# A change to a kernel

A Trainium2 kernel in raw Bass. Each change is traced through the code before it is run; then its result is given, and at the end why.

## The inputs

From the reference program:

~~~python
kernel_name = 'mk_perceiver_d4_seqx_r4_9ec9ea'
~~~

The reference program's inputs, by name, type and shape:

~~~text
x: float32 [16, 64, 256]
ctx_1024: float32 [16, 1601, 256]
mask_Bx1xSxS2_ff0: float32 [16, 1, 64, 1601]
mask_Bx1x1xS2_if1: int32 [16, 1, 1, 1601]
L0_xattn_Wq: float32 [256, 256]
L0_xattn_bq: float32 [256]
L0_xattn_Wk: float32 [256, 256]
L0_xattn_bk: float32 [256]
L0_xattn_Wv: float32 [256, 256]
L0_xattn_bv: float32 [256]
L0_xattn_Wo: float32 [256, 256]
L0_xattn_bo: float32 [256]
L0_attn_w_in: float32 [768, 256]
L0_attn_w_out: float32 [256, 256]
L0_ffn_w_gate: float32 [768, 256]
L0_ffn_w_up: float32 [768, 256]
L0_ffn_w_down: float32 [256, 768]
L1_xattn_Wq: float32 [256, 256]
L1_xattn_bq: float32 [256]
L1_xattn_Wk: float32 [256, 256]
L1_xattn_bk: float32 [256]
L1_xattn_Wv: float32 [256, 256]
L1_xattn_bv: float32 [256]
L1_xattn_Wo: float32 [256, 256]
L1_xattn_bo: float32 [256]
L1_attn_Wq: float32 [256, 256]
L1_attn_bq: float32 [256]
L1_attn_Wk: float32 [256, 64]
L1_attn_bk: float32 [64]
L1_attn_Wv: float32 [256, 64]
L1_attn_bv: float32 [64]
L1_attn_Wo: float32 [256, 256]
L1_attn_bo: float32 [256]
L1_ffn_wf: float32 [256, 256]
L1_ffn_uf: float32 [256, 256]
L1_ffn_bf: float32 [256]
L1_ffn_wi: float32 [256, 256]
L1_ffn_ui: float32 [256, 256]
L1_ffn_bi: float32 [256]
L1_ffn_wc: float32 [256, 256]
L1_ffn_uc: float32 [256, 256]
L1_ffn_bc: float32 [256]
L1_ffn_wo: float32 [256, 256]
L1_ffn_uo: float32 [256, 256]
L1_ffn_bo: float32 [256]
L1_ffn_in_c: float32 [256]
L2_xattn_Wq: float32 [256, 256]
L2_xattn_bq: float32 [256]
L2_xattn_Wk: float32 [256, 256]
L2_xattn_bk: float32 [256]
L2_xattn_Wv: float32 [256, 256]
L2_xattn_bv: float32 [256]
L2_xattn_Wo: float32 [256, 256]
L2_xattn_bo: float32 [256]
L2_attn_Wq: float32 [256, 256]
L2_attn_Wk: float32 [256, 256]
L2_attn_Wv: float32 [256, 256]
L2_attn_Wo: float32 [256, 256]
L2_attn_q_scale: float32 [16]
L2_attn_k_scale: float32 [16]
L2_ffn_centroid: float32 [8, 256]
L2_ffn_Wg: float32 [8, 256, 684]
L2_ffn_bg: float32 [8, 684]
L2_ffn_W1: float32 [8, 256, 684]
L2_ffn_b1: float32 [8, 684]
L2_ffn_W2: float32 [8, 684, 256]
L2_ffn_b2: float32 [8, 256]
L3_xattn_Wq: float32 [256, 256]
L3_xattn_bq: float32 [256]
L3_xattn_Wk: float32 [256, 256]
L3_xattn_bk: float32 [256]
L3_xattn_Wv: float32 [256, 256]
L3_xattn_bv: float32 [256]
L3_xattn_Wp: float32 [256, 256]
L3_xattn_bp: float32 [256]
L3_attn_W_dq: float32 [128, 256]
L3_attn_W_uq: float32 [256, 128]
L3_attn_W_dkv: float32 [128, 256]
L3_attn_W_uk: float32 [256, 128]
L3_attn_W_uv: float32 [256, 128]
L3_attn_W_o: float32 [256, 256]
L3_ffn_router_w: float32 [8, 256]
L3_ffn_w1: float32 [8, 512, 256]
L3_ffn_b1: float32 [8, 512]
L3_ffn_w2: float32 [8, 256, 512]
L3_ffn_b2: float32 [8, 256]
~~~

## The kernel

This version passes the check below. Parts that the changes do not touch are left out, as marked.

~~~python
from contextlib import ExitStack
import numpy as np
import concourse.bass as bass
from concourse import mybir
from concourse.alu_op_type import AluOpType as ALU
F32 = mybir.dt.float32
F32R = mybir.dt.float32r
I32 = mybir.dt.int32
ACT = mybir.ActivationFunctionType
AX = mybir.AxisListType.X
RMAX = bass.bass_isa.ReduceOp.max
P = 128
B, S, D, H = 16, 64, 256, 16
HD = D // H
C = D // P
T = B * S // P
NT = B * S
# ... lines 18 to 24 left out
E_MOE, TOPK = 8, 2
BLOCK = 2 * P
BLOCKS = TOPK * NT // BLOCK + E_MOE - 1
# ... lines 28 to 35 left out
CONSTS = [('ident', 128), ('pairblk', 32), ('pairmask', 2), ('cosine', 64), ('sine', 64), ('before', 64)]
class Kernel:
    def __init__(self, nc, dram):
        self.nc, self.dram = nc, dram
        self.sems, self.counts, self.spare, self.nm = {}, {}, [], 0
        self.ps = nc.alloc_psum_tensor("ps", [P, 8, 512], F32)
        self.X = nc.alloc_sbuf_tensor("X", [P, T, D], F32)
        self.XNT = nc.alloc_sbuf_tensor("XNT", [P, C, NT], F32)
        self.cols = nc.alloc_sbuf_tensor("cols", [P, 2 * len(BIAS_COLS)], F32)
        self.cst = {n: nc.alloc_sbuf_tensor(f"c_{n}", [P, w], F32) for n, w in CONSTS}
# ... lines 46 to 49 left out
        for name in ('raw_in0', 'raw_in1', 'sent0', 'sent1', *(f'back{t}' for t in range(T))):
            self.sems[name] = nc.alloc_semaphore("gather_" + name)
        for L in (2, 3):
            for n in ('sorted', 'done'):
                dram[f'{n}{L}'] = nc.dram_tensor(f"{n}{L}", (BLOCKS * BLOCK, D), F32).ap()
# ... lines 55 to 71 left out
    def at(self, name, n):
        return self[name], self.begun.get(name, 0) + n
# ... lines 74 to 81 left out
def load_state(k):
    nc, st = k.nc, Stage(k)
    def sp():
        sp = nc.sync
        for name, w in CONSTS:
            sp.dma_start(k.cst[name][:], k.dram[f"c_{name}"]).then_inc(st['const'], 16)
        sp.dma_start(k.cols[:], k.dram["bias_cols"]).then_inc(st['const'], 16)
        sp.dma_start(k.X[:], k.dram["x"].rearrange("(t p) d -> p t d", p=P)).then_inc(st['x_in'], 16)
        sp.wait_ge(*st.at('const', 16 * len(CONSTS) + 16))
        sp.wait_ge(*st.at('x_in', 16))
    def dve():
        v = nc.vector
        v.wait_ge(*st.at('x_in', 16))
        for t in range(T):
            v.bn_stats(k.stats[:, t, :], k.X[:, t, :])
# ... lines 97 to 99 left out
def store_state(k):
    nc, st = k.nc, Stage(k)
    nc.all_engine_barrier()
    nc.sync.dma_start(k.dram["out"].rearrange("(t p) d -> p t d", p=P), k.X[:]).then_inc(st['x_out'], 16)
    nc.sync.wait_ge(*st.at('x_out', 16))
def layernorm_dve(k, st, xn):
# ... lines 106 to 113 left out
    for t in range(T):
        v.tensor_scalar(xn[:, t, :], k.X[:, t, :], k.mv[:, t, 0:1], k.rstd[:, t:t + 1], ALU.subtract,
                        ALU.mult).then_inc(st['xn'], 1)
    st.made(ln_mv=T, ln_var=1, ln_rstd=1, xn=T)
# ... lines 118 to 121 left out
    st.made(ln_std=1)
def layernorm_act_turned(k, st):
    a = k.nc.scalar
    for tp in range(T // 2):
        a.wait_ge(*st.at('xn_turned', tp + 1))
        a.copy(k.XNT[:, :, tp * 256:(tp + 1) * 256],
               k.ps[:, 6 + tp % 2, :].rearrange("p (c t) -> p c t", c=C)).then_inc(st['xnt'], 1)
    st.made(xnt=T // 2)
def layernorm_pe(k, st, xn):
    pe = k.nc.tensor
    for tp in range(T // 2):
        if tp >= 2:
            pe.wait_ge(*st.at('xnt', tp - 1))
        for u in range(2):
            t = 2 * tp + u
            pe.wait_ge(*st.at('xn', t + 1))
            for c in range(C):
                turned = pe.transpose(k.ps[:, 6 + tp % 2, c * 256 + u * P:c * 256 + (u + 1) * P],
                                      xn[:, t, c * P:(c + 1) * P], k.cst['ident'][:])
        turned.then_inc(st['xn_turned'], 1)
    st.made(xn_turned=T // 2)
# ... lines 143 to 151 left out
    st.made(o_mm=T)
def out_project_dve(k, st):
    v = k.nc.vector
    for t in range(T):
        v.wait_ge(*st.at('o_mm', t + 1))
        v.tensor_tensor(k.X[:, t, :], k.ps[:, t % 4, 0:D], k.X[:, t, :], ALU.add).then_inc(st['x_added'], 1)
        v.wait_ge(*st.at('x_added', t + 1))
        v.bn_stats(k.stats[:, t, :], k.X[:, t, :])
    st.made(x_added=T)
def add_transposed_pe(k, st, src):
    pe = k.nc.tensor
    for tp in range(T // 2):
        for u in range(2):
            t = 2 * tp + u
            for c in range(C):
                turned = pe.transpose(k.ps[:, tp, u * D + c * P:u * D + (c + 1) * P], src[:, c, t * P:(t + 1) * P],
                                      k.cst['ident'][:])
        turned.then_inc(st['o_turned'], 1)
    st.made(o_turned=T // 2)
def add_transposed_dve(k, st):
    v = k.nc.vector
    for tp in range(T // 2):
        xs = k.X[:, 2 * tp:2 * tp + 2, :].rearrange("p t d -> p (t d)")
        v.wait_ge(*st.at('o_turned', tp + 1))
        v.tensor_tensor(xs, k.ps[:, tp, :], xs, ALU.add).then_inc(st['x_pair'], 1)
        v.wait_ge(*st.at('x_pair', tp + 1))
        for u in range(2):
            v.bn_stats(k.stats[:, 2 * tp + u, :], k.X[:, 2 * tp + u, :])
    st.made(x_pair=T // 2)
def add_row_pool(k, st, after):
# ... lines 182 to 184 left out
    g.tensor_tensor(k.X[:], k.X[:], k.row[:].unsqueeze(1).broadcast_to([P, T, D]), ALU.add).then_inc(st['row_added'], 1)
    st.made(row_added=1)
def project_pe(k, st, w, src, banks, mm, out, first=0):
    pe, nin, i = k.nc.tensor, w.shape[1], first
    for m in range(w.shape[2] // P):
        for n in range(NT // 512):
            bank = banks[(i - first) % len(banks)]
            if i - first >= len(banks):
                pe.wait_ge(*st.at(out, i - len(banks) + 1))
            for c in range(nin):
                made = pe.matmul(k.ps[:, bank, :], w[:, c, m * P:(m + 1) * P], src[:, c, n * 512:(n + 1) * 512],
# ... lines 196 to 198 left out
def project_act(k, st, dst, banks, mm, out, bias=None, first=0):
    a, i = k.nc.scalar, first
    for m in range(dst.shape[1]):
        for n in range(NT // 512):
            a.wait_ge(*st.at(mm, i + 1))
            o, s = dst[:, m, n * 512:(n + 1) * 512], k.ps[:, banks[(i - first) % len(banks)], :]
            if bias is None:
                a.copy(o, s).then_inc(st[out], 1)
# ... lines 207 to 209 left out
def project_dve(k, st, dst, banks, mm, out, scale, bias=None, first=0):
# ... lines 211 to 220 left out
        self.st, self.name, self.n = st, name, 0
# ... lines 222 to 235 left out
def cross_attention(k, L, scale, mask=None, wo='Wo', bo='bo'):
    nc, ps, dram, cst = k.nc, k.ps, k.dram, k.cst
    name = f"L{L}_xattn_"
    st = Stage(k)
# ... lines 240 to 257 left out
    both = st.tile("both", [P, P])
# ... lines 259 to 352 left out
    def pe():
        pe = nc.tensor
        free = {}
        def bank(n):
            if n in free:
                pe.wait_ge(*free[n])
        def scores(h, i):
# ... lines 360 to 364 left out
            for m, (qp, kp) in enumerate(PASSES):
                for r in range(ROWS):
                    if m == 0:
                        bank(r)
# ... lines 369 to 373 left out
        def turn(u, i):
            if i == 0:
                pe.wait_ge(*st.at('exp', ROWS * (u + 1)))
            for a, x in enumerate(blocks(i)):
                w = rows_of(x)
                bank(turn_bank(u, i) + a)
                free[turn_bank(u, i) + a] = turned_out(u, i)
                for r in range(ROWS):
                    mm = pe.transpose(ps[0:w, turn_bank(u, i) + a, r * P:(r + 1) * P], prob[u % 2][:, r, x * P:x * P + w],
                                      cst['ident'][:])
            mm.then_inc(st['t_mm'], 1)
        def make_keys(h, i):
# ... lines 386 to 388 left out
            bank(to)
# ... lines 390 to 399 left out
        def make_values(b, n):
# ... lines 401 to 404 left out
            bank(to)
# ... lines 406 to 427 left out
        def spread_denominators(u):
# ... lines 429 to 431 left out
            for r in range(ROWS):
                mm = pe.matmul(ps[32 * r:32 * r + 32, HEADS, 2 * P:3 * P], cst['pairblk'][:], diag[:, r, :], start=True,
# ... lines 434 to 445 left out
        def project_out(t):
# ... lines 447 to 449 left out
            bank(UNIT)
# ... lines 451 to 483 left out
    def turned_copy(copy, sem, u, i):
        w, nb = rows_of(blocks(i)[-1]), len(blocks(i))
        copy(prob_t[0:w, ring(u, i), 0:nb, :], ps[0:w, turn_bank(u, i):turn_bank(u, i) + nb, :]).then_inc(st[sem], 1)
# ... lines 487 to 491 left out
    def values_copy(copy, sem, b, n):
        w, nb = rows_of(blocks(n)[-1]), len(blocks(n))
        copy(vals[b % 2][0:w, 2 * n:2 * n + nb, :],
             ps[0:w, value_bank(b, n), 0:nb * D].rearrange("p (t d) -> p t d", d=D)).then_inc(st[sem], 1)
    def dve():
# ... lines 497 to 502 left out
        def add_out(t):
# ... lines 504 to 506 left out
            v.tensor_tensor(k.X[:, t, :], ps[:, UNIT, 0:D], k.X[:, t, :], ALU.add).then_inc(st['x_added'], 1)
            v.wait_ge(*st.at('x_added', t + 1))
            v.bn_stats(k.stats[:, t, :], k.X[:, t, :])
# ... lines 510 to 562 left out
            v.tensor_tensor(both[:], ps[:, HEADS, g * P:(g + 1) * P], rmask[:], ALU.mult).then_inc(st['both'], 1)
# ... lines 564 to 603 left out
    def act():
# ... lines 605 to 617 left out
        def queries(b):
# ... lines 619 to 624 left out
            for h in range(2):
                a.activation(q_heads[:, :, h * S:(h + 1) * S], qt[:, :, b * S:(b + 1) * S], ACT.Copy,
                             scale=cst['pairmask'][:, h:h + 1]).then_inc(st['q_heads'], 1)
        def weights_high(n, w, raw):
            a.wait_ge(*st.at(n, 16))
            a.copy(w[:, 0], raw).then_inc(st['w_hi'], 1)
        def first_high(i):
            a.wait_ge(*st.at(f'first{i}', 16))
            a.copy(ctx[:, 0, :, columns(i)], first_ctx[:, :, columns(i)]).then_inc(st['ctx_hi'], 1)
# ... lines 634 to 641 left out
        for u, i, attend, score, chunk, pairs in steps():
            b = u // 2 + 1
            if attend and turned_by_act(u, i):
                turned_ready(a, u, i)
                turned_copy(a.copy, 'pt_act', u, i)
# ... lines 647 to 650 left out
            for n in pairs:
                if values_by_act(n):
                    a.wait_ge(*st.at('v_mm', 7 * b + n + 1))
                    values_copy(a.copy, 'v_act', b, n)
# ... lines 655 to 657 left out
    def pool():
# ... lines 659 to 662 left out
        def first_low(i):
            p.wait_ge(*st.at('ctx_hi', i + 1))
            p.tensor_tensor(ctx[:, 1, :, columns(i)], first_ctx[:, :, columns(i)], ctx[:, 0, :, columns(i)].bitcast(F32),
                            ALU.subtract).then_inc(st['ctx_lo'], 1)
# ... lines 667 to 694 left out
        first_low(0)
        weights_low(1, wv, raw_wv)
        for i in range(1, CH):
            first_low(i)
        if mask == 'add':
            mask_row(0)
        for u, i, attend, score, chunk, pairs in steps():
# ... lines 702 to 708 left out
            if i == 4 and attend:
# ... lines 710 to 712 left out
                for r in range(ROWS):
                    p.tensor_tensor(diag[:, r, :], cst['ident'][:], rden[:, r:r + 1].broadcast_to([P, P]),
# ... lines 715 to 727 left out
    st.made(Wk=16, Wv=16, Wq=16, wout=16, row=16, ln_std=1, q_mm=2 * C, q=2 * C, w_hi=2, w_lo=2, padded=1, ctx_hi=CH,
            ctx_own=CH * (B - 1), ctx_lo=CH * B, ctx0=32 * (B - 1), ctx1=32 * (B - 1), k_mm=CH * n, k_lo=CH * n, v_mm=7 * B,
            v_act=4 * B, v_dve=3 * B, q_heads=2 * B, q_hi=B, q_lo=B, s_mm=CH * n, s_out=ROWS * CH * n, nmx=n, exp=ROWS * n,
            rden=n, diag=ROWS * n, t_mm=STEPS * n, pt_act=4 * n, pt_dve=3 * n, pv_mm=STEPS * n, rm_mm=n, rmask=n, both=n,
            heads=n, o_mm=T, x_added=T)
    st.made(**{f'first{i}': 16 for i in range(CH)})
    if mask:
        st.made(mask0=per_mask * B // 2, mask1=per_mask * B // 2, mk=B)
    if mask == 'fill':
        st.made(kf=CH * n, kept=B, k_hi_own=CH * n)
    else:
        st.made(k_hi_act=2 * n, k_hi_dve=2 * n)
# ... lines 740 to 742 left out
def self_attention(k, L, scale, table):
    nc, ps, cst, XNT, dram = k.nc, k.ps, k.cst, k.XNT, k.dram
    name = f"L{L}_attn_"
    st = Stage(k)
# ... lines 747 to 772 left out
    def begin_pool():
        p = nc.gpsimd
        p.memset(vals[:], 0.0).then_inc(st['zeroed'], 1)
        p.tensor_copy(ident_r[:], cst['ident'][:])
# ... lines 777 to 788 left out
        st.made(row=16)
    st.made(zeroed=1, table_parts=len(bias_parts), in_table=16, **{'in_' + n: 16 for n in w})
    if L == 2:
        st.made(in_headsel=16)
# ... lines 793 to 801 left out
        st.made(q_mm=4, q_out=4, k_mm=4, k_out=4)
# ... lines 803 to 828 left out
    def pe():
# ... lines 830 to 861 left out
        def turn(G, i):
# ... lines 863 to 870 left out
            for r in range(ROWS):
                mm = pe.transpose(ps[:, TURN + i % 2, r * P:(r + 1) * P],
                                  pr[G % 2][:, r, UNITS * a + 2 * g:UNITS * a + 2 * g + 2, :].rearrange("p b k -> p (b k)"),
                                  cst['ident'][:])
# ... lines 875 to 889 left out
        def out(G):
# ... lines 891 to 893 left out
            for u in range(2):
# ... lines 895 to 897 left out
                for c in range(C):
                    o = OT[:, c, t * P:(t + 1) * P]
                    if wo is None:
                        mm = pe.transpose(ps[:, TURN + u, c * P:(c + 1) * P], o, cst['ident'][:])
# ... lines 902 to 918 left out
    def dve():
# ... lines 920 to 940 left out
        def add_out(t):
            v.wait_ge(*st.at('o_mm', t + 1))
            v.tensor_tensor(k.X[:, t, :], ps[:, TURN + t % 2, 0:D], k.X[:, t, :], ALU.add).then_inc(st['x_added'], 1)
            v.wait_ge(*st.at('x_added', t + 1))
            v.bn_stats(k.stats[:, t, :], k.X[:, t, :])
# ... lines 946 to 958 left out
    def act():
        a = nc.scalar
        if q_scale != 1.0:
            a.activation(q_masks[:], cst['pairmask'][:], ACT.Copy, scale=q_scale).then_inc(st['q_masks'], 1)
            a.wait_ge(*st.at('q_masks', 1))
        masks = cst['pairmask'] if q_scale == 1.0 else q_masks
# ... lines 965 to 972 left out
        def values_out(n):
# ... lines 974 to 976 left out
            for h in range(2):
                o = vals[:, 2 * n:2 * n + 2, h, :].rearrange("p t (j h d) -> p t j h d", h=2, d=HD)[:, :, :, h, :]
                s = ps[:, TURN + n, :].rearrange("p (t j h d) -> p t j h d", t=2, h=2, d=HD)[:, :, :, h, :]
                a.copy(o, s).then_inc(st['values'], 1)
# ... lines 981 to 991 left out
        for G in range(GROUPS):
            for i in range(4):
# ... lines 994 to 996 left out
                a.copy(pt[i % 2][:], ps[:, TURN + i % 2, :]).then_inc(st['pt'], 1)
# ... lines 998 to 1000 left out
            for bb in range(2):
                o = OT[:, :, 256 * G:256 * G + 256].rearrange("p g (x b q) -> p x g b q", x=2, b=2)[:, :, :, bb, :]
                s = ps[:, OUT + bb, 0:256].rearrange("p (x g q) -> p x g q", x=2, g=C)
                if bv is None:
                    a.copy(o, s).then_inc(st['ot'], 1)
# ... lines 1006 to 1021 left out
        st.made(sv_mm=T // 2)
    if q_scale != 1.0:
        st.made(q_masks=1)
    st.made(q_masked=4 * C, values=T, ss_mm=GROUPS, smax=GROUPS, shifted=2 * GROUPS, sexp=2 * GROUPS,
            total=2 * GROUPS, rtotal=2 * GROUPS, probs=2 * GROUPS, st_mm=4 * GROUPS, pt=4 * GROUPS, so_mm=4 * GROUPS,
            ot=OUTS * GROUPS, o_mm=T, x_added=T)
# ... lines 1028 to 1030 left out
def rotated(k, st, name, w, qt, kt):
    nc, ps, cst = k.nc, k.ps, k.cst
# ... lines 1033 to 1048 left out
    def dve():
        v = nc.vector
        for i, (x, n, m, cols) in enumerate(blocks):
# ... lines 1052 to 1054 left out
            for u, (o, col, by) in enumerate(((x[:, m, cols], 'b' + n, 'cosine'), (swapped[i % 4][:], 'b' + n + 's', 'sine'))):
                v.scalar_tensor_tensor(by_batch(o), by_batch(ps[:, 2 * (i % 4) + u, :]), k.col(name + col)[:, m:m + 1],
                                       cst[by][:].unsqueeze(1).broadcast_to([P, 8, S]), ALU.add, ALU.mult).then_inc(st['rot_parts'], 1)
# ... lines 1058 to 1065 left out
    st.made(rot_mm=8, rot_parts=16, rot_sum=8)
def silu_normed(k, st, name, w, qt, kt, headsel, vals):
    nc, ps = k.nc, k.ps
# ... lines 1069 to 1074 left out
    def pe():
# ... lines 1076 to 1103 left out
        for i in range(len(blocks)):
            pe.wait_ge(*st.at('ratio', 3 + i // 4))
            for u in range(4):
                t = 4 * (i % 2) + u
                mm = pe.matmul(ps[:, i, u * P:(u + 1) * P], wide[:, t, i // 2, :], k.cst['ident'][:], start=True, stop=True)
# ... lines 1109 to 1145 left out
    st.made(silu_mm=12, silu=8, squares=8, norm_mm=1, norm=1, ratio=4, spread=8, by_norm=8)
def latent_projections(k, st, w, qt, kt, scale):
    nc, ps = k.nc, k.ps
# ... lines 1149 to 1175 left out
    def act():
# ... lines 1177 to 1179 left out
        for m in range(C):
            a.wait_ge(*st.at('uq_mm', m + 1))
            a.copy(a_uq[:, m, :], ps[:, m, 0:D]).then_inc(st['uq_out'], 1)
        a.wait_ge(*st.at('uv_mm', 1))
        a.copy(veff[:, 0, :], ps[:, 3, 0:D]).then_inc(st['uv_out'], 1)
        a.wait_ge(*st.at('uk_mm', 1))
        a.copy(keff[:, 0, :], ps[:, 2, 0:D]).then_inc(st['uk_out'], 1)
# ... lines 1187 to 1190 left out
    st.made(uq_mm=C, uq_out=C, uv_mm=1, uv_out=1, uk_mm=1, uk_out=1, lat_mm=2, lat_out=2, ckv_mm=2, ckv_out=2, q_mm=4,
            q_out=4, k_mm=4, k_out=4)
    return veff, ckv
def quantized_ffn(k):
    nc, ps, xq = k.nc, k.ps, k.XNT
# ... lines 1196 to 1198 left out
    st = Stage(k)
# ... lines 1200 to 1214 left out
    use = {what: i for i, what in enumerate(order)}
# ... lines 1216 to 1235 left out
    def pe():
        pe = nc.tensor
        layernorm_pe(k, st, xn)
        def turn(i, n):
# ... lines 1240 to 1242 left out
            for j in range(3):
                if i:
                    pe.wait_ge(*st.at('w_turned', 3 * (i - 1) + j + 1))
                for u, (a, b) in enumerate(blocks[4 * j:4 * j + 4]):
                    mm = pe.transpose(ps[:, j, u * P:(u + 1) * P], w[:, b, a * P:(a + 1) * P], k.cst['ident'][:])
# ... lines 1248 to 1266 left out
    def act():
# ... lines 1268 to 1274 left out
        def turn(i, n):
            flat = turned[n][:].rearrange("p i o -> p (i o)")
            for j in range(3):
                a.wait_ge(*st.at('turn_mm', 3 * i + j + 1))
                a.copy(flat[:, 512 * j:512 * j + 512], ps[:, j, :]).then_inc(st['w_turned'], 1)
# ... lines 1280 to 1310 left out
    def dve():
# ... lines 1312 to 1388 left out
        for t in range(T):
            v.wait_ge(*st.at('o_mm', t + 1))
            v.tensor_tensor(k.X[:, t, :], ps[:, t, 0:D], k.X[:, t, :], ALU.add).then_inc(st['x_added'], 1)
            v.wait_ge(*st.at('x_added', t + 1))
            v.bn_stats(k.stats[:, t, :], k.X[:, t, :])
# ... lines 1394 to 1399 left out
    st.made(weights=48, w_quant=3, turn_mm=9, w_turned=9, up_mm=2 * NF, up_out=2 * NF, gate_mm=2 * NF, gate_out=2 * NF,
            o_mm=T, scaled=len(scaled), quantized=len(quantized), whole=len(whole), sigmoid=NF, gated=NF, hidden=NF, step_big=5,
            step_all=5, step_ready=5, x_added=T)
    nc.all_engine_barrier()
    st.close('w_quant', 'turn_mm', 'w_turned', 'quantized', 'scaled', 'sigmoid', 'gated', 'hidden', 'step_big', 'whole')
def recurrent_ffn(k):
    nc, ps = k.nc, k.ps
    st = Stage(k)
# ... lines 1408 to 1419 left out
    def pe():
# ... lines 1421 to 1426 left out
        def given(t):
            for m in range(C):
                if t >= 2:
                    pe.wait_ge(*st.at('gate_act', 4 * (t - 2) + 2 * m + 2))
                for i, n in ((0, 2), (2, 1)):
                    pe.matmul(ps[:, gate_bank(t, m, i), 0:n * S].rearrange("p (i s) -> p i s", s=S), k.cst['ident'][:],
# ... lines 1433 to 1457 left out
    def act():
# ... lines 1459 to 1471 left out
        a.copy(last[:], ps[:, 0, 0:C * S].rearrange("p (c s) -> p c s", c=C)).then_inc(st['uo_out'], 1)
# ... lines 1473 to 1500 left out
    st.made(pre_mm=16, pre_out=16, cell0=B + 1, cell1=B + 1, gate_mm=4 * B, gate_act=4 * B, cell_kept=2 * B, cell_new=2 * B,
            uo_mm=1, uo_out=1, out_sum=C, out_tanh=C, **{'in_' + n: 16 for n in w})
# ... lines 1503 to 1506 left out
def clear_sorted(k, st, zeros):
    sp = k.nc.sync
    sp.wait_ge(*st.at('zeros', 1))
    for L in (2, 3):
        sp.dma_start(k.dram[f'sorted{L}'].rearrange("(s p) d -> p s d", p=P),
                     zeros[:].unsqueeze(1).broadcast_to([P, BLOCKS * 2, D])).then_inc(st[f'cleared{L}'], 16)
def expert_choice_dve(k, st, logits, in_tile, sums):
# ... lines 1514 to 1518 left out
    before = k.cst['before'][:].rearrange("p (a b) -> p a b", a=n).unsqueeze(1).broadcast_to([P, T, n, n])
# ... lines 1520 to 1564 left out
def expert_places_dve(k, st, counted, block_row, part, first, second, weights, chosen, top, row_of, place, share):
    v, n = k.nc.vector, E_MOE
    did = Tally(st, 'place_dve')
    before = k.cst['before'][:].rearrange("p (a b) -> p a b", a=n)
    taken, start, grid = st.tile("taken", [P, n]), st.tile("start", [P, n]), st.tile("grid", [P, n, n])
    end, ended, which = st.tile("end", [P, n]), st.tile("ended", [P, BLOCKS, n]), st.tile("which", [P, BLOCKS])
# ... lines 1571 to 1582 left out
    v.tensor_tensor(ended[:], end[:].unsqueeze(1).broadcast_to([P, BLOCKS, n]),
                    block_row.unsqueeze(2).broadcast_to([P, BLOCKS, n]), ALU.is_le).then_inc(*did.up())
# ... lines 1585 to 1600 left out
    v.tensor_reduce(share[:], picked[:, 2:4], AX, ALU.add).then_inc(st['share'], 1)
    did.close()
def expert_ffn(k, L):
    nc, ps, XNT, dram = k.nc, k.ps, k.XNT, k.dram
# ... lines 1605 to 1613 left out
    PIECES = [(j * C * F, (j + 1) * C * F) for j in range(UPS)] + [(W_OUT, W_ALL)]
    NP = len(PIECES)
    sorted_rows, done_rows = dram[f'sorted{L}'], dram[f'done{L}']
    st = Stage(k)
    router = st.tile("router", [P, C, n])
    bout = st.tile("bout", [n, D])
    places = st.tile("places", [P, 2 * P + BLOCKS + 1])
    lower, ones, block_row, part = places[:, 0:P], places[:, P:2 * P], places[:, 2 * P:2 * P + BLOCKS], places[:, 2 * P + BLOCKS:]
    raw = [st.tile(f"raw{i}", [P, W_ALL + UPS * NF]) for i in range(2)]
    parts = [st.tile(f"parts{i}", [P, 2, W_ALL], F32R) for i in range(2)]
    bias = [st.tile(f"bias{i}", [P, UPS * NF]) for i in range(2)]
    xn = st.tile("xn", [P, T, D])
    we, wet = st.tile("we", [P, T, n]), st.tile("wet", [n, NT])
    in_tile, sums = st.tile("in_tile", [P, 4 + T + 1, n]), [st.tile(f"sums{i}", [P, 4 + T, n]) for i in range(3)]
    chosen_none, chosen = in_tile[:, 4:], in_tile[:, 4:4 + T]
    row_of, place = st.tile("row_of", [P, BLOCKS], I32), st.tile("place", [P, 2, T], I32)
    share = st.tile("share", [P, 2, T])
    rows = [st.tile(f"rows{i}", [P, 2, D]) for i in range(2)]
    x_parts = [st.tile(f"x_parts{i}", [P, 2, C, BLOCK], F32R) for i in range(2)]
    hid = [st.tile(f"hid{i}", [FT, 2, NF, BLOCK], F32R) for i in range(2)]
    act_o = [st.tile(f"act{i}", [FT, BLOCK]) for i in range(2)] if gated else None
    done = [st.tile(f"done{i}", [P, 2, D]) for i in range(2)]
    back = raw[0][:, 0:2 * T * D].rearrange("p (t d) -> p t d", d=D) if gated else st.tile("back", [P, 2 * T, D])
    csq, xsq = (st.tile("csq", [P, C, n]), st.tile("xsq", [P, T])) if gated else (None, None)
    TURNED, COUNTS, OUT = 6, 5, 4
    def hidden_banks(j, q):
        g = PAIRS * j + q
        return (2 * (g % 2), 2 * (g % 2) + 1) if gated else (g % 4, g % 4)
    def summed(j, q, u=UPS - 1):
        return st.at('up_mm', UPS * (PAIRS * j + q) + u + 1)
    def weights_ready(engine, j, i):
        if j == 0:
            engine.wait_ge(*st.at('first_lo', i + 1))
        else:
            engine.wait_ge(*st.at('w_lo', NP * (j - 1) + i + 1))
    def raw_in(j):
        return st.at(f'raw_in{j % 2}', 16 * ((j + 1) // 2)) if j else st.at('first_in', 16)
    def sp():
        sp = nc.sync
        sp.dma_start(router[:], by_rows(dram[name + ('centroidT' if gated else 'routerT')])).then_inc(st['route_in'], 16)
        sp.dma_start(bout[:], dram[name + 'bout']).then_inc(st['route_in'], 16)
        sp.dma_start(places[:], dram['c_places']).then_inc(st['route_in'], 16)
        sp.dma_start(raw[0][:], dram[name + 'table'][0:P]).then_inc(st['first_in'], 16)
        def load_rows(j):
            sp.dma_start(rows[j % 2][:], sorted_rows[j * BLOCK:(j + 1) * BLOCK].rearrange("(s p) d -> p s d", p=P)
                         ).then_inc(st[f'rows_in{j % 2}'], 16)
        sp.wait_ge(*st.at('sent0', 16 * T))
        load_rows(0)
        sp.wait_ge(*st.at('sent1', 16 * T))
        load_rows(1)
        def store_rows(j):
            sp.wait_ge(*st.at('done', j + 1))
            sp.dma_start(done_rows[j * BLOCK:(j + 1) * BLOCK].rearrange("(s p) d -> p s d", p=P), done[j % 2][:]
                         ).then_inc(st[f'stored{j % 2}'], 16)
        for j in range(BLOCKS):
            if j + 2 < BLOCKS:
                sp.wait_ge(*st.at('x_mm', j + 1))
                load_rows(j + 2)
            if j >= 2:
                store_rows(j - 2)
        store_rows(BLOCKS - 2)
        store_rows(BLOCKS - 1)
    def pe():
        pe = nc.tensor
        layernorm_pe(k, st, xn)
        pe.wait_ge(*st.at('route_in', 48))
        pe.wait_ge(*st.at('xnt', T // 2))
        for t in range(T):
            for c in range(C):
                mm = pe.matmul(ps[:, 0, t * n:(t + 1) * n], XNT[:, c, t * P:(t + 1) * P], router[:, c, :], start=(c == 0),
                               stop=(c == C - 1))
        mm.then_inc(st['route_mm'], 1)
        if gated:
            pe.wait_ge(*st.at('squares', 1))
            for c in range(C):
                mm = pe.matmul(ps[:, 1, 0:T * n].rearrange("p (t e) -> p t e", e=n), ones,
                               csq[:, c:c + 1, :].broadcast_to([P, T, n]), start=(c == 0), stop=(c == C - 1))
            mm.then_inc(st['sq_mm'], 1)
        pe.wait_ge(*st.at('chosen', 1))
        pe.matmul(ps[:, COUNTS, 0:(T + 1) * n], lower, chosen_none.rearrange("p t e -> p (t e)"), start=True, stop=False)
        pe.wait_ge(*st.at('summed_tiles', 3))
        pe.matmul(ps[:, COUNTS, 0:(T + 1) * n], ones, sums[2][:, 3:].rearrange("p t e -> p (t e)"), start=False,
# ... lines 1696 to 1707 stand in the diff
                pe.wait_ge(*st.at('x_lo', j - 1))
            pe.wait_ge(*st.at(f'rows_in{j % 2}', 16 * (j // 2 + 1)))
            for c in range(C):
                for s in range(2):
                    mm = pe.transpose(ps[:, bank, c * BLOCK + s * P:c * BLOCK + (s + 1) * P], rows[j % 2][:, s, c * P:(c + 1) * P],
                                      k.cst['ident'][:])
            mm.then_inc(st['x_mm'], 1)
        def hidden(j):
# ... lines 1716 to 1722 stand in the diff
                    bank = hidden_banks(j, q)[u]
                    if gated and u == 0 and g >= 2:
                        pe.wait_ge(*st.at('gate_out', 2 * (g - 1)))
                    elif g >= (2 if gated else 4):
                        pe.wait_ge(*st.at('hid_lo', g - (1 if gated else 3)))
                    if q == 0:
                        weights_ready(pe, j, u)
                    for a in range(2):
                        w0 = PIECES[u][0] + (2 * q + a) * FT
                        for c in range(C):
                            for i, (wp, xp) in enumerate(PASSES):
                                mm = pe.matmul(ps[0:FT, bank, a * BLOCK:(a + 1) * BLOCK], w[:, wp, w0 + c * F:w0 + c * F + FT],
                                               x[:, xp, c, :], start=(c == 0 and i == 0), stop=(c == C - 1 and i == 2))
                    mm.then_inc(st['up_mm'], 1)
                if q == PAIRS - 2 and j + 1 < BLOCKS:
                    turn_rows(j + 1)
        def out(j):
            pe.wait_ge(*st.at('hid_lo', PAIRS * (j + 1)))
            weights_ready(pe, j, NP - 1)
            if j:
                pe.wait_ge(*st.at('done', j))
            for s in range(2):
                for m in range(NF):
                    for q, (a, b) in enumerate(PASSES):
                        mm = pe.matmul(ps[:, OUT, s * D:(s + 1) * D], hid[j % 2][:, a, m, s * P:(s + 1) * P],
                                       parts[j % 2][0:FT, b, W_OUT + m * D:W_OUT + (m + 1) * D], start=(m == 0 and q == 0),
                                       stop=(m == NF - 1 and q == 2))
            mm.then_inc(st['o_mm'], 1)
        turn_rows(0)
        for j in range(BLOCKS):
            hidden(j)
# ... lines 1754 to 1759 stand in the diff
        def cut(j, i):
            w0, w1 = PIECES[i]
            if i == 0:
                a.wait_ge(*raw_in(j))
            if j >= 2:
                if i == NP - 1:
                    a.wait_ge(*st.at('o_mm', j - 1))
                else:
                    a.wait_ge(*summed(j - 2, PAIRS - 1))
            a.copy(parts[j % 2][:, 0, w0:w1], raw[j % 2][:, w0:w1]).then_inc(st['w_hi'], 1)
        def rows_high(j):
            a.wait_ge(*st.at('x_mm', j + 1))
            if j >= 2:
                a.wait_ge(*summed(j - 2, PAIRS - 1))
            a.copy(x_parts[j % 2][:, 0], ps[:, TURNED + j % 2, :].rearrange("p (c t) -> p c t", c=C)).then_inc(st['x_hi'], 1)
        def copy_bias(j):
            if j >= 2:
                a.wait_ge(*st.at('up_out', 2 * PAIRS * (j - 1)))
            a.copy(bias[j % 2][:], raw[j % 2][:, W_ALL:]).then_inc(st['bias'], 1)
        for i in range(NP):
            cut(0, i)
        copy_bias(0)
        a.wait_ge(*st.at('route_mm', 1))
        flat = we[:].rearrange("p t e -> p (t e)")
        if gated:
            a.wait_ge(*st.at('distance', 1))
            a.activation(flat, flat, ACT.Sqrt).then_inc(st['logits'], 1)
        else:
# ... lines 1788 to 1796 stand in the diff
            for q in range(PAIRS):
                g = PAIRS * j + q
                first, last = hidden_banks(j, q)
                a.wait_ge(*summed(j, q, 0))
                if q == 0:
                    a.wait_ge(*st.at('bias', j + 1))
                if gated and g >= 1:
                    a.wait_ge(*st.at('up_out', 2 * g))
                for m in range(2):
                    half = ps[0:FT, first, m * BLOCK:(m + 1) * BLOCK]
                    col = bias[j % 2][0:FT, 2 * q + m:2 * q + m + 1]
                    if gated:
                        a.activation(act_o[m][:], half, ACT.Silu, bias=col).then_inc(st['gate_out'], 1)
                    else:
                        a.activation(half, half, ACT.Gelu, bias=col).then_inc(st['up_out'], 1)
                if j + 1 < BLOCKS and q < NP - 1:
                    cut(j + 1, q)
                    if q == 0:
                        copy_bias(j + 1)
                if gated and j + 1 < BLOCKS and q == PAIRS - 1:
                    rows_high(j + 1)
                a.wait_ge(*st.at('up_out', 2 * (g + 1)))
                if j >= 2:
                    a.wait_ge(*st.at('o_mm', j - 1))
                a.copy(hid[j % 2][:, 0, 2 * q:2 * q + 2, :],
                       ps[0:FT, last, :].rearrange("p (m t) -> p m t", m=2)).then_inc(st['hid_hi'], 1)
            if j + 1 < BLOCKS:
                cut(j + 1, NP - 1)
    def pool():
        p = nc.gpsimd
# ... lines 1827 to 1843 stand in the diff
        for j in range(1, BLOCKS):
            for i in range(NP):
                p.wait_ge(*st.at('w_hi', NP * j + i + 1))
                w0, w1 = PIECES[i]
                p.tensor_tensor(parts[j % 2][:, 1, w0:w1], raw[j % 2][:, w0:w1], parts[j % 2][:, 0, w0:w1].bitcast(F32),
                                ALU.subtract).then_inc(st['w_lo'], 1)
            if j + 2 < BLOCKS:
                p.wait_ge(*st.at('w_lo', NP * j))
                p.wait_ge(*st.at('bias', j + 1))
                read_weights(j + 2)
        def gather(i):
            for t in range(T):
                if i:
                    p.wait_ge(*st.at(f'back{t}', 16))
                p.indirect_dma_start(back[:, 2 * t + i, :], None, done_rows[0:(BLOCKS - 1 + i) * BLOCK],
                                     bass.IndirectOffsetOnAxis(ap=place[:, i, t:t + 1], axis=0)).then_inc(st[f'back{t}'], 16)
        p.wait_ge(*st.at('w_lo', NP * (BLOCKS - 1)))
        p.wait_ge(*st.at('bias', BLOCKS))
        for i in range(2):
            p.wait_ge(*st.at(f'stored{i}', 16 * ((BLOCKS - i) // 2)))
        gather(0)
        p.wait_ge(*st.at('stored0', 16 * ((BLOCKS + 1) // 2)))
        gather(1)
    def dve():
        v = nc.vector
        layernorm_dve(k, st, xn)
        flat = we[:].rearrange("p t e -> p (t e)")
        if gated:
            did = Tally(st, 'dist_dve')
            v.wait_ge(*st.at('route_in', 48))
            v.tensor_tensor(csq[:], router[:], router[:], ALU.mult).then_inc(st['squares'], 1)
            v.wait_ge(*st.at('xn', T))
            for t in range(T):
                v.tensor_tensor_reduce(raw[1][:, t * D:(t + 1) * D], xn[:, t, :], xn[:, t, :], 1.0, 0.0, ALU.mult, ALU.add,
                                       xsq[:, t:t + 1]).then_inc(*did.up())
            v.wait_ge(*did.now())
            v.wait_ge(*st.at('sq_mm', 1))
            v.tensor_tensor(we[:], ps[:, 1, 0:T * n].rearrange("p (t e) -> p t e", e=n),
                            xsq[:].unsqueeze(2).broadcast_to([P, T, n]), ALU.add).then_inc(*did.up())
            v.wait_ge(*did.now())
            v.wait_ge(*st.at('route_mm', 1))
            v.scalar_tensor_tensor(flat, ps[:, 0, 0:T * n], -2.0, flat, ALU.mult, ALU.add).then_inc(*did.up())
            v.wait_ge(*did.now())
            v.tensor_scalar(flat, flat, 1e-12, None, ALU.max).then_inc(st['distance'], 1)
            did.close()
        v.memset(in_tile[:], 0.0)
        for tile in sums:
            v.memset(tile[:], 0.0)
        v.wait_ge(*st.at('logits', 1))
        first, second, top = expert_choice_dve(k, st, we, in_tile, sums)
        counted = ps[:, COUNTS, 0:(T + 1) * n].rearrange("p (t e) -> p t e", e=n)
        expert_places_dve(k, st, counted, block_row, part, first, second, we, chosen, top, row_of, place, share)
        def first_low(i):
            w0, w1 = PIECES[i]
# ... lines 1898 to 1908 stand in the diff
                v.wait_ge(*summed(j - 2, PAIRS - 1))
            v.tensor_copy(x_parts[j % 2][:, 0], ps[:, TURNED + j % 2, :].rearrange("p (c t) -> p c t", c=C)).then_inc(st['x_hi'], 1)
        def rows_low(j):
            v.wait_ge(*st.at('x_hi', j + 1))
            v.tensor_tensor(x_parts[j % 2][:, 1], ps[:, TURNED + j % 2, :].rearrange("p (c t) -> p c t", c=C),
                            x_parts[j % 2][:, 0].bitcast(F32), ALU.subtract).then_inc(st['x_lo'], 1)
        def block_out(j):
            v.wait_ge(*st.at('o_mm', j + 1))
            if j >= 2:
                v.wait_ge(*st.at(f'stored{j % 2}', 16 * (j // 2)))
            v.tensor_copy(done[j % 2][:].rearrange("p s d -> p (s d)"), ps[:, OUT, :]).then_inc(st['done'], 1)
        if not gated:
            rows_high(0)
        rows_low(0)
        for j in range(BLOCKS):
            for q in range(PAIRS):
                g = PAIRS * j + q
                last = hidden_banks(j, q)[-1]
                if gated:
                    v.wait_ge(*summed(j, q))
                    for m in range(2):
                        half = ps[0:FT, last, m * BLOCK:(m + 1) * BLOCK]
                        v.wait_ge(*st.at('gate_out', 2 * g + m + 1))
                        v.scalar_tensor_tensor(half, half, bias[j % 2][0:FT, NF + 2 * q + m:NF + 2 * q + m + 1], act_o[m][:],
                                               ALU.add, ALU.mult).then_inc(st['up_out'], 1)
                v.wait_ge(*st.at('hid_hi', g + 1))
                if gated:
                    v.wait_ge(*st.at('up_out', 2 * (g + 1)))
                v.tensor_tensor(hid[j % 2][:, 1, 2 * q:2 * q + 2, :], ps[0:FT, last, :].rearrange("p (m t) -> p m t", m=2),
                                hid[j % 2][:, 0, 2 * q:2 * q + 2, :].bitcast(F32), ALU.subtract).then_inc(st['hid_lo'], 1)
                if q == PAIRS - 2 and j + 1 < BLOCKS and not gated:
                    rows_high(j + 1)
                    rows_low(j + 1)
            if gated and j + 1 < BLOCKS:
                rows_low(j + 1)
# ... lines 1944 to 1953 stand in the diff
                                       ALU.add).then_inc(st['x_added'], 1)
                if gated and i:
                    v.wait_ge(*st.at('x_added', T + t + 1))
                    v.bn_stats(k.stats[:, t, :], k.X[:, t, :])
    sp()
    pe()
    act()
# ... lines 1961 to 1967 stand in the diff
            hid_lo=PAIRS * BLOCKS, o_mm=BLOCKS, done=BLOCKS, x_added=2 * T)
    st.made(**{f'back{t}': 32 for t in range(T)})
    if gated:
        st.made(gate_out=2 * PAIRS * BLOCKS, squares=1, sq_mm=1, distance=1)
    nc.all_engine_barrier()
    st.close('route_in', 'first_in', 'rows_in0', 'rows_in1', 'stored0', 'stored1', 'route_mm', 'chosen', 'summed_tiles', 'rank_mm',
             'routed', 'we_mm', 'we_out', 'bias_mm', 'bias_added', 'logits', 'route_shifted', 'route_exp', 'row_of', 'place',
             'share', 'first_lo', 'bias', 'x_mm', 'x_hi', 'x_lo', 'hid_hi', 'hid_lo', 'done', *(('sq_mm', 'distance') if gated else ()))
def constants():
    p = np.arange(P)
    out = {'ident': np.eye(P)}
    out['pairblk'] = (p[:, None] // S == np.arange(32)[None] // HD)
    out['pairmask'] = ((p[:, None] % 32) // HD == np.arange(2)[None])
    out['headmask'] = (p[:, None] // HD == np.arange(H // 2)[None])
    d = p % HD
    freq = np.exp(-(np.float32(2 * (d // 2)) / np.float32(HD)) * np.log(np.float32(10000.0)), dtype=np.float32)
    angle = (np.arange(S, dtype=np.float32)[None] * freq[:, None]).astype(np.float32)
    out['cosine'] = np.cos(angle)
    out['sine'] = np.sin(angle) * np.where(d % 2 == 0, -1.0, 1.0)[:, None]
    e = np.arange(E_MOE)
    out['before'] = np.tile((e[None] < e[:, None]).reshape(1, -1), (P, 1))
    return {n: np.ascontiguousarray(a, np.float32) for n, a in out.items()}
def score_biases():
    q = (np.arange(P) % S)[:, None, None, None, None]
    h = (np.arange(P) // S)[:, None, None, None, None]
    r, g = np.arange(ROWS)[None, :, None, None, None], np.arange(C)[None, None, :, None, None]
    k = np.arange(S)[None, None, None, None, :] + 0 * np.arange(2)[None, None, None, :, None]
    slopes = (2.0 ** (-8.0 / H * (8 * g + 2 * r + h + 1.0))).astype(np.float32)
    alibi = np.where(k > q, NEG_SCORE, slopes * (k - q).astype(np.float32))
    causal = np.where(k > q, NEG_SCORE, 0.0) + 0 * g
    return [np.ascontiguousarray(a.reshape(P, -1, 256), np.float32) for a in (alibi, causal)]
def weight_rows(into, outof, biases, rows):
    cols = []
    for w in into:
        cols.append(w.reshape(E_MOE, C, P, -1).transpose(0, 2, 1, 3).reshape(E_MOE, P, -1))
    for w, width in [(outof, D)] + [(b[:, :, None], 1) for b in biases]:
        w = w.reshape(E_MOE, -1, rows, width).transpose(0, 2, 1, 3).reshape(E_MOE, rows, -1)
        cols.append(np.concatenate([w, np.zeros((E_MOE, P - rows, w.shape[2]), w.dtype)], axis=1))
    return np.concatenate(cols, axis=2).reshape(E_MOE * P, -1)
def lay_out(inp):
    a = {k: np.asarray(v) for k, v in inp.items()}
    cols = dict(a)
    swap = np.arange(D).reshape(-1, 2)[:, ::-1].reshape(-1)
    group = (np.arange(D) // HD // 4) * HD + np.arange(D) % HD
    cols['L1_attn_bqs'] = a['L1_attn_bq'][swap]
    for n in ('bk', 'bv'):
        cols[f'L1_attn_{n}'] = a[f'L1_attn_{n}'][group]
    cols['L1_attn_bks'] = a['L1_attn_bk'][group][swap]
    for n in ('q_scale', 'k_scale'):
        cols[f'L2_attn_{n}'] = np.repeat(a[f'L2_attn_{n}'], HD)
    out = {'x': a['x'].reshape(NT, D)}
    out['ctx_t'] = a['ctx_1024'].transpose(0, 2, 1)
    out['mask_f'] = a['mask_Bx1xSxS2_ff0'][:, 0]
    out['mask_i'] = a['mask_Bx1x1xS2_if1'][:, 0, 0]
    out['bias_cols'] = np.concatenate([cols[n].reshape(C, P).T for n in BIAS_COLS], axis=1)
    out['bias_rows'] = np.stack([a[n] for n in BIAS_ROWS])
    for L in (0, 1, 2, 3):
        for n in ('Wq', 'Wk', 'Wv', 'Wo' if L < 3 else 'Wp'):
            w = a[f'L{L}_xattn_{n}']
            out[f'L{L}_xattn_{n}'] = w.T if L == 1 else w
    w_in = a['L0_attn_w_in'].T
    for i, n in enumerate(('Wq', 'Wk', 'Wv')):
        out[f'L0_attn_{n}'] = w_in[:, i * D:(i + 1) * D]
        out[f'L2_attn_{n}'] = a[f'L2_attn_{n}'].T
    out['L0_attn_Wo'] = a['L0_attn_w_out'].T
    out['L2_attn_Wo'] = a['L2_attn_Wo'].T
    out['L1_attn_Wq'], out['L1_attn_Wqs'] = a['L1_attn_Wq'], a['L1_attn_Wq'][:, swap]
    out['L1_attn_Wk'], out['L1_attn_Wks'] = a['L1_attn_Wk'][:, group], a['L1_attn_Wk'][:, group][:, swap]
    out['L1_attn_Wv'], out['L1_attn_Wo'] = a['L1_attn_Wv'][:, group], a['L1_attn_Wo']
    for n in ('w_gate', 'w_up', 'w_down'):
        out[f'L0_ffn_{n}'] = a[f'L0_ffn_{n}']
    for n in ('wf', 'wi', 'wc', 'wo', 'uf', 'ui', 'uc', 'uo'):
        out[f'L1_ffn_{n}'] = a[f'L1_ffn_{n}'].T
    for n in ('W_dq', 'W_uk', 'W_uv'):
        out[f'L3_attn_{n}'] = a[f'L3_attn_{n}']
    for n in ('W_dq', 'W_uq', 'W_dkv', 'W_o'):
        out[f'L3_attn_{n}T'] = a[f'L3_attn_{n}'].T
    out['L2_ffn_centroidT'] = a['L2_ffn_centroid'].T
    out['L2_ffn_bout'], out['L3_ffn_bout'] = a['L2_ffn_b2'], a['L3_ffn_b2']
    out['L3_ffn_routerT'] = a['L3_ffn_router_w'].T
# ... lines 2048 to 2050 left out
    out['c_places'] = np.concatenate([p[:, None] < p[None], np.ones((P, P)), np.tile(BLOCK * np.arange(BLOCKS), (P, 1)), p[:, None]],
# ... lines 2052 to 2072 left out
def kernel(**inputs):
# ... lines 2074 to 2077 left out
    dram = {n: nc.dram_tensor(f"in_{n}", a.shape, mybir.dt.from_np(a.dtype), kind="ExternalInput").ap()
            for n, a in arrays.items()}
    dram['out'] = nc.dram_tensor("out", (NT, D), F32, kind="ExternalOutput").ap()
# ... lines 2081 to 2083 left out
~~~

## The check

Each version is built for the chip and then run in the instruction-level simulator with its race detector on. The run must end, and the outputs must be finite and agree with the reference within bounds. A version can fail by a data race, a semaphore race, a deadlock, NaN or inf, wrong values, a read of memory that it has not written, or a refusal by the build. The simulator fills memory that was never written with NaN and refuses most reads of bytes that still belong to an earlier tile.

## Change 1, to the kernel above

~~~diff
--- before.py
+++ after.py
@@ -1696,12 +1696,9 @@
                   stop=True).then_inc(st['rank_mm'], 1)
         pe.wait_ge(*st.at('routed', 1))
         for t in range(T):
-            bank = 2 + t % 2
-            if t >= 2:
-                pe.wait_ge(*st.at('bias_added', t - 1))
-            pe.transpose(ps[0:n, bank, 0:P], we[:, t, :], k.cst['ident'][:]).then_inc(st['we_mm'], 1)
-            pe.wait_ge(*st.at('we_out', t + 1))
-            pe.matmul(ps[:, bank, 256:512], wet[:, t * P:(t + 1) * P], bout[:], start=True, stop=True).then_inc(st['bias_mm'], 1)
+            mm = pe.transpose(ps[0:n, 2 + t // 4, t % 4 * P:(t % 4 + 1) * P], we[:, t, :], k.cst['ident'][:])
+            if t % 4 == 3:
+                mm.then_inc(st['we_mm'], 1)
         def turn_rows(j):
             bank = TURNED + j % 2
             if j >= 2:
@@ -1716,7 +1713,7 @@
             w, x = parts[j % 2], x_parts[j % 2]
             pe.wait_ge(*st.at('x_lo', j + 1))
             if j == 0:
-                pe.wait_ge(*st.at('bias_added', T))
+                pe.wait_ge(*st.at('we_out', 2))
             for q in range(PAIRS):
                 g = PAIRS * j + q
                 for u in range(UPS):
@@ -1754,6 +1751,10 @@
             if j:
                 out(j - 1)
         out(BLOCKS - 1)
+        for t in range(T):
+            mm = pe.matmul(ps[:, t // 2, t % 2 * D:(t % 2 + 1) * D], wet[:, t * P:(t + 1) * P], bout[:], start=True, stop=True)
+            if t % 2:
+                mm.then_inc(st['bias_mm'], 1)
     def act():
         a = nc.scalar
         layernorm_act(k, st)
@@ -1788,9 +1789,9 @@
             a.copy(flat, ps[:, 0, 0:T * n]).then_inc(st['logits'], 1)
         a.wait_ge(*st.at('route_shifted', 1))
         a.activation(we[:], we[:], ACT.Exp).then_inc(st['route_exp'], 1)
-        for t in range(T):
-            a.wait_ge(*st.at('we_mm', t + 1))
-            a.copy(wet[:, t * P:(t + 1) * P], ps[0:n, 2 + t % 2, 0:P]).then_inc(st['we_out'], 1)
+        for i in range(2):
+            a.wait_ge(*st.at('we_mm', i + 1))
+            a.copy(wet[:, i * 512:(i + 1) * 512], ps[0:n, 2 + i, :]).then_inc(st['we_out'], 1)
         if gated:
             rows_high(0)
         for j in range(BLOCKS):
@@ -1827,17 +1828,19 @@
         def read_weights(j):
             p.indirect_dma_start(raw[j % 2][:], None, dram[name + 'table'],
                                  bass.IndirectOffsetOnAxis(ap=row_of[:, j:j + 1], axis=0)).then_inc(st[f'raw_in{j % 2}'], 16)
-        def send(i):
-            for t in range(T):
+        def send(i, tiles):
+            for t in tiles:
                 p.indirect_dma_start(sorted_rows, bass.IndirectOffsetOnAxis(ap=place[:, i, t:t + 1], axis=0), xn[:, t, :],
                                      None).then_inc(st[f'sent{i}'], 16)
         p.wait_ge(*st.at('place', 1))
         p.wait_ge(*st.at('xn', T))
         p.wait_ge(*st.at(f'cleared{L}', 16))
-        send(0)
+        send(0, range(T))
+        send(1, range(T // 2))
+        p.wait_ge(*st.at('rows_in0', 16))
         p.wait_ge(*st.at('row_of', 1))
         read_weights(1)
-        send(1)
+        send(1, range(T // 2, T))
         p.wait_ge(*st.at('first_lo', NP))
         p.wait_ge(*st.at('bias', 1))
         read_weights(2)
@@ -1898,11 +1901,8 @@
             v.wait_ge(*st.at('w_hi', i + 1))
             v.tensor_tensor(parts[0][:, 1, w0:w1], raw[0][:, w0:w1], parts[0][:, 0, w0:w1].bitcast(F32),
                             ALU.subtract).then_inc(st['first_lo'], 1)
-        for t in range(T):
-            v.wait_ge(*st.at('bias_mm', t + 1))
-            v.tensor_tensor(k.X[:, t, :], ps[:, 2 + t % 2, 256:512], k.X[:, t, :], ALU.add).then_inc(st['bias_added'], 1)
-            if 1 <= t <= NP:
-                first_low(t - 1)
+        for i in range(NP):
+            first_low(i)
         def rows_high(j):
             v.wait_ge(*st.at('x_mm', j + 1))
             if j >= 2:
@@ -1944,10 +1944,16 @@
             if j:
                 block_out(j - 1)
         block_out(BLOCKS - 1)
+        for tp in range(T // 2):
+            xs = k.X[:, 2 * tp:2 * tp + 2, :].rearrange("p t d -> p (t d)")
+            v.wait_ge(*st.at('bias_mm', tp + 1))
+            v.tensor_tensor(xs, ps[:, tp, :], xs, ALU.add).then_inc(st['bias_added'], 1)
         v.wait_ge(*st.at('share', 1))
         for i in range(2):
             for t in range(T):
                 v.wait_ge(*st.at(f'back{t}', 16 * (i + 1)))
+                if i == 0:
+                    v.wait_ge(*st.at('bias_added', t // 2 + 1))
                 if i:
                     v.wait_ge(*st.at('x_added', t + 1))
                 v.scalar_tensor_tensor(k.X[:, t, :], back[:, 2 * t + i, :], share[:, i, t:t + 1], k.X[:, t, :], ALU.mult,
@@ -1961,7 +1967,7 @@
     pool()
     dve()
     st.made(route_in=48, route_mm=1, logits=1, route_shifted=1, route_exp=1, chosen=1, summed_tiles=3, routed=1, rank_mm=1, row_of=1, place=1,
-            share=1, we_mm=T, we_out=T, bias_mm=T, bias_added=T, sent0=16 * T, sent1=16 * T, first_lo=NP, first_in=16, raw_in0=16 * (BLOCKS // 2),
+            share=1, we_mm=2, we_out=2, bias_mm=T // 2, bias_added=T // 2, sent0=16 * T, sent1=16 * T, first_lo=NP, first_in=16, raw_in0=16 * (BLOCKS // 2),
             raw_in1=16 * (BLOCKS // 2), rows_in0=16 * ((BLOCKS + 1) // 2), rows_in1=16 * (BLOCKS // 2),
             stored0=16 * ((BLOCKS + 1) // 2), stored1=16 * (BLOCKS // 2), bias=BLOCKS, w_hi=NP * BLOCKS, w_lo=NP * (BLOCKS - 1),
             x_mm=BLOCKS, x_hi=BLOCKS, x_lo=BLOCKS, up_mm=UPS * PAIRS * BLOCKS, up_out=2 * PAIRS * BLOCKS, hid_hi=PAIRS * BLOCKS,
~~~

### Trace

1. The hunks in the diff's order.
 - PE routing: eight transposes of `we` go to banks 2 and 3 at 128-column offsets. `we_mm` rises at t=3 and t=7. The bias matmuls leave this place.
 - `hidden(0)`: the wait `bias_added` T becomes `we_out` 2.
 - PE tail: eight bias matmuls go into banks 0 to 3, and `bias_mm` rises at each odd t.
 - ACT: two 512-column copies into `wet`.
 - Pool: `send` takes a tile list. Half of `send(1)` moves ahead of a new `rows_in0` wait and `read_weights(1)`.
 - DVE: the bias loop goes, and `first_low` runs alone.
 - DVE tail: four paired adds into X, and a `bias_added` wait in the combine loop.
 - `st.made`: new counts.

2. Transposes. `ps[0:n, 2 + t // 4, t % 4 * P:(t % 4 + 1) * P]` gives bank 2 columns 0–127 for t=0, bank 2 columns 384–511 for t=3, bank 3 columns 0–127 for t=4 and bank 3 columns 384–511 for t=7. The output is [8, 128] from `we[:, t, :]` of [128, 8], the same operand shapes as before, in FP32. Does each transpose's clearing of the written bits lose its neighbours? The Trainium skill's PSUM page says `first_mm` clears bits and not data, and nothing accumulates here, so columns written earlier stay. The increment sits on the fourth transpose, and the TensorE page states that matmuls complete in program order, so `we_mm` 1 covers all of bank 2.

3. ACT copies. For i=0 it waits `we_mm` 1 and reads bank 2, 512 columns, into `wet[:, 0:512]`; for i=1 it waits for 2 and reads bank 3 into columns 512–1023. Column t*128 of `wet` therefore holds tile t: t=5 is bank 3 columns 128–255, landing at 640–767. Can PE write a bank that ACT is reading? During copy 0 PE writes bank 3, then bank 6 in `turn_rows(0)`. Neither is bank 2. `wet` is [n, NT], fully written.

4. `hidden(0)` reuse of banks 0 to 3. What had the removed `bias_added` T wait covered? Banks 2 and 3 now have ACT as sole reader, and `we_out` 2 covers both copies. Bank 0 held the router product, read by ACT or DVE before `logits`; bank 1, gated only, was read by DVE before `distance`. PE has already waited `routed`, which DVE work raises after `logits`. Bank 5 (COUNTS) is not among the hidden banks, and bank 4 is first used in `out(0)`. The wait on `x_lo` stays. The weights are covered by `weights_ready`, with `first_lo`.

5. DVE head. `first_low(i)` previously ran at t=1..NP between adds; it now runs for i in 0..NP-1 in the same order, still under `w_hi` i+1. All NP pieces get their low halves, so `first_lo` still ends at NP. ACT makes its `cut(0, i)` calls before waiting on routing, so no wait cycle appears.

6. PE tail. The last `out(14)` (BLOCKS = 2048/256 + 7 = 15) begins with `hid_lo` at PAIRS*15. Does any reader still hold banks 0 to 3? DVE's low subtraction is the last reader per pair, and it waits `hid_hi`, which follows ACT's activations and copy. In the gated case the Silu read of the first bank precedes `up_out`, hence `hid_lo`. All banks 0–3 are free. The matmul for t writes bank t//2, columns (t%2)*256: t=0 bank 0 columns 0–255, t=7 bank 3 columns 256–511. The second `start=True` in a bank clears bits only, and each group is a single matmul. `wet` is covered by PE's earlier `we_out` 2, `bout` by `route_in` 48. `bias_mm` reaches 4.

7. DVE tail. For tp=0 it waits `bias_mm` 1, then reads bank 0 while PE may write bank 1: different banks. `xs` is X tiles 2tp and 2tp+1 as 512 columns, matching bank layout t%2*256. One PSUM and one SBUF input is legal. In the combine loop, i=0 and t=0 needs `bias_added` 1, t=7 needs 4; this closes the same-engine read after write that the VectorE page warns the drain does not. The i=1 trip still waits `x_added` t+1. Does anything read X between its former and present bias add? Layernorm reads precede, and `bn_stats` comes only in the i=1 trip.

8. Pool order. `send(0)` gives `sent0` 128; `send(1)` for t=0..3 gives 64 of `sent1`; then Pool waits `rows_in0` 16. Sync issues `load_rows(0)` after `sent0` alone, so this wait depends on nothing later on Pool. Then `read_weights(1)` and t=4..7 bring `sent1` to 128, and sync proceeds. No cycle.

9. May a second-choice row be written into block 0 while `load_rows(0)` reads it? Sync never waited for `sent1` before that load, and the former Pool code had no wait holding `send(1)` behind it, so correctness rests on `place[:, 1]` avoiding rows 0–255. `gather(0)`, which leaves out the last block, suggests that choice 0 is the lower-numbered expert and choice 1 the higher, so block 0 takes choice 0 only. The lines fixing this are left out, but they are unchanged. The new code orders half of the second sends after the load and leaves the other half as unordered as before; the set of unordered pairs only shrinks.

10. Can another increment meet the new `rows_in0` wait? The second increment comes from `load_rows(2)`, issued after `x_mm` 1, which needs PE's own `rows_in0` 16. So the first sixteen have landed before the second load starts. Pool's `stored0` 112 wait stands in the same relation to block 14's store, whose start follows DVE's wait for 112.

11. Counts. `we_mm`=2, `we_out`=2, `bias_mm`=4, `bias_added`=4 agree with steps 2 to 7; `sent1` remains 128. All four names are still in the close list, after the barrier, so the second expert layer starts from the right base.

12. Weighing: no step led to a fault. The riskiest accesses are the tail matmuls into banks 0–3, closed by `pe.wait_ge(*st.at('hid_lo', PAIRS * (j + 1)))` in `out(14)`, and the early second sends beside `load_rows(0)`, whose closing placement lines are hidden but unchanged. The forecast is a pass.

Verdict before the run: it passes the check (chance of passing: 84 in 100).

### Result

The version passed the check.

## Why change 1 passed

A near version failed with a data race:

~~~text
PsumBankConflict: PSUM bank conflict (core 0): DVE READ(ps) and the earlier PE WRITE(ps) both use PSUM bank 0, partitions 0-31, and nothing orders them: the earlier instruction is PE instruction #25022 and engine DVE is only synchronized with PE instructions through #25021.
Prior Instruction I-44477 :  PE Matmult out=[dt.float32@ps_set+256:[[4096, 128], [1, 256]]] in=[dt.float32@bout_201_set:[[256, 8], [1, 256]], dt.float32@wet_211_set+128:[[1024, 8], [1, 128]]] start_tensor_calc=True stop_tensor_calc=True tile_size=(32, 128) tile_position=(0, 0)  update:S[s118_bias_mm]++1
[cut]
~~~

From that version to this one:

~~~diff
--- before.py
+++ after.py
@@ -1753,6 +1753,7 @@
         out(BLOCKS - 1)
         for t in range(T):
-            pe.matmul(ps[:, t // 2, t % 2 * D:(t % 2 + 1) * D], wet[:, t * P:(t + 1) * P], bout[:], start=True,
-                      stop=True).then_inc(st['bias_mm'], 1)
+            mm = pe.matmul(ps[:, t // 2, t % 2 * D:(t % 2 + 1) * D], wet[:, t * P:(t + 1) * P], bout[:], start=True, stop=True)
+            if t % 2:
+                mm.then_inc(st['bias_mm'], 1)
     def act():
         a = nc.scalar
@@ -1944,7 +1945,8 @@
                 block_out(j - 1)
         block_out(BLOCKS - 1)
-        for t in range(T):
-            v.wait_ge(*st.at('bias_mm', t + 1))
-            v.tensor_tensor(k.X[:, t, :], ps[:, t // 2, t % 2 * D:(t % 2 + 1) * D], k.X[:, t, :], ALU.add).then_inc(st['bias_added'], 1)
+        for tp in range(T // 2):
+            xs = k.X[:, 2 * tp:2 * tp + 2, :].rearrange("p t d -> p (t d)")
+            v.wait_ge(*st.at('bias_mm', tp + 1))
+            v.tensor_tensor(xs, ps[:, tp, :], xs, ALU.add).then_inc(st['bias_added'], 1)
         v.wait_ge(*st.at('share', 1))
         for i in range(2):
@@ -1952,5 +1954,5 @@
                 v.wait_ge(*st.at(f'back{t}', 16 * (i + 1)))
                 if i == 0:
-                    v.wait_ge(*st.at('bias_added', t + 1))
+                    v.wait_ge(*st.at('bias_added', t // 2 + 1))
                 if i:
                     v.wait_ge(*st.at('x_added', t + 1))
@@ -1966,5 +1968,5 @@
     dve()
     st.made(route_in=48, route_mm=1, logits=1, route_shifted=1, route_exp=1, chosen=1, summed_tiles=3, routed=1, rank_mm=1, row_of=1, place=1,
-            share=1, we_mm=2, we_out=2, bias_mm=T, bias_added=T, sent0=16 * T, sent1=16 * T, first_lo=NP, first_in=16, raw_in0=16 * (BLOCKS // 2),
+            share=1, we_mm=2, we_out=2, bias_mm=T // 2, bias_added=T // 2, sent0=16 * T, sent1=16 * T, first_lo=NP, first_in=16, raw_in0=16 * (BLOCKS // 2),
             raw_in1=16 * (BLOCKS // 2), rows_in0=16 * ((BLOCKS + 1) // 2), rows_in1=16 * (BLOCKS // 2),
             stored0=16 * ((BLOCKS + 1) // 2), stored1=16 * (BLOCKS // 2), bias=BLOCKS, w_hi=NP * BLOCKS, w_lo=NP * (BLOCKS - 1),
~~~

The riskiest place is the bias tail. Eight matmuls now fill banks 0 to 3, two per bank: t=0 in columns 0–255 and t=1 in columns 256–511 of bank 0. DVE must read a bank only once both have finished. `if t % 2:` before `mm.then_inc(st['bias_mm'], 1)` raises the count only on the odd t. The TensorE page says matmuls complete in order, so count tp+1 covers both halves. `v.wait_ge(*st.at('bias_mm', tp + 1))` then guards `ps[:, tp, :]`, while PE has only later banks left to write.

The near version raised `bias_mm` at every t, and DVE waited for t + 1. Its add for t=0 could run beside the matmul for t=1. The message names exactly that write: `ps_set+256`, with `wet_211_set+128`, against a DVE read of bank 0. The columns are disjoint. The deciding rule, from the PSUM page, is that two engines collide by bank and quadrant, not by address.

The kernel before the change alternated banks 2 and 3, and `pe.wait_ge(*st.at('bias_added', t - 1))` held PE off a bank until its add was done.

Reuse of banks 0 to 3 is closed by the `hid_lo` wait in `out(14)`.

On a chip. No chip run of this version is shown, and a pass in the simulator leaves that open.

The trace in hindsight. Step 7, with step 6, decided it: `bias_mm` 1 comes after both halves of bank 0, so DVE reads bank 0 while PE writes bank 1. It did not spell out that one increment per matmul would have collided. Step 9 rested on left-out placement lines and a guess that choice 0 is the lower-numbered expert. The pass shows no race reported for the early second sends on this run; it does not prove that reading for other inputs. The trace also left unremarked that the first four `send(1)` calls now precede the `row_of` wait; the lines writing `place` are left out, and this run raised no fault there.

When several matmuls are packed into one PSUM bank and quadrant and another engine drains it, check that the count the reader waits for is reached only after the last write there, or that PE is held off until the reader is done, even if the columns are disjoint.
